# A change to a kernel

A Trainium2 kernel in raw Bass for eight cores. Each change is traced through the code before it is run; then its result is given, and at the end why.

## The inputs

From the reference program:

~~~python
kernel_name = 'mk_macaron_d1_jaxref_1024_85dbb9'
def setup_inputs(seed: int = 0):
    np.random.seed(seed)
    _w = jnp.asarray
    def _L0_attn_setup():
        import jax, jax.numpy as jnp
        import numpy as np
        key = jax.random.key(seed)
        kx, kt = jax.random.split(key)
        b, n, d = (4, 4096, 1024)
        x = jax.random.normal(kx, (b, n, d), dtype=jnp.float32)
        t = jax.random.normal(kt, (n, d), dtype=jnp.float32)
        return {'x': x, 't': t}
    _L0_attn_in = _L0_attn_setup()
    def _L0_ffn_setup():
        import jax, jax.numpy as jnp
        import numpy as np
        DIM = 1024
        HIDDEN = 3072
        SCALE = 1.0 / 127.0
        def _dequant(w_int, dtype):
            return w_int.astype(dtype) * jnp.asarray(SCALE, dtype)
        key = jax.random.key(seed)
        k_x, k_g, k_u, k_d = jax.random.split(key, 4)
        x = jax.random.normal(k_x, (4, 2048, DIM), dtype=jnp.float32)
        w_gate = jax.random.randint(k_g, (HIDDEN, DIM), -127, 128, dtype=jnp.int32)
        w_up = jax.random.randint(k_u, (HIDDEN, DIM), -127, 128, dtype=jnp.int32)
        w_down = jax.random.randint(k_d, (DIM, HIDDEN), -127, 128, dtype=jnp.int32)
        return {'x': x, 'w_gate': w_gate, 'w_up': w_up, 'w_down': w_down}
    _L0_ffn_in = _L0_ffn_setup()
    _d = {
        "L0_attn_x": _L0_attn_in["x"],
        "L0_attn_t": _L0_attn_in["t"],
        "L0_ffn_w_gate": _L0_ffn_in["w_gate"],
        "L0_ffn_w_up": _L0_ffn_in["w_up"],
        "L0_ffn_w_down": _L0_ffn_in["w_down"],
    }
    _x0 = _d["L0_attn_x"]
    _d["L0_attn_x"] = jax.random.normal(jax.random.fold_in(jax.random.key(seed), 1), (8, 8192, 1024), dtype=_x0.dtype)
    del _x0
    return _d
~~~

## The kernel

This version passes the check below. Parts that the changes do not touch are left out, as marked.

~~~python
import contextlib
import math
import numpy as np
import ml_dtypes
import concourse.bass as bass
import concourse.mybir as mybir
from concourse.bass_utils import run_bass_kernel_spmd
F32 = mybir.dt.float32
BF16 = mybir.dt.bfloat16
I32 = mybir.dt.int32
AF = mybir.ActivationFunctionType
ALU = mybir.AluOpType
SEQ, DIM, HID, KLEN = 8192, 1024, 3072, 4096
P = 128
SCALE = float(np.float32(1.0 / 127.0))
EPS = 1e-5
MAGIC = 0x5F3759DF
NTILE = SEQ // P
NBLK = NTILE // 4
NCH = DIM // P
NHT = HID // P
# ... lines 22 to 28 stand in the diff
def _host_constants():
    p = np.arange(P)
    n1p = 2 * (p & 63) + (p >> 6)
    s = np.arange(NS)
# ... lines 33 to 38 stand in the diff
    a = 2 * np.pi * np.outer(n, n) / P
    c_w = np.concatenate([np.cos(a), np.sin(a)], axis=1)
    th = 2 * np.pi * (s[:, None, None] + 0.5) * (n[None, :, None] + 128 * np.arange(64)[None, None, :]) / NFFT
# ... lines 42 to 48 stand in the diff
    def up(self, ins):
        ins.then_inc(self.sem, 1)
        self.n += 1
class Kernel:
    def __init__(self):
# ... lines 54 to 60 stand in the diff
        self.out_h = d("out", [NTILE, P, DIM], F32, kind="ExternalOutput").ap()
        self.s_w = {k: d("s_w" + k, [P, NHT * DIM], BF16, kind="Internal").ap() for k in "gud"}
        self.s_that = d("s_that", [NGRP, P, 2 * NS * P], BF16, kind="Internal").ap()
        self.s_x1 = d("s_x1", [NGRP, P, 64, P], BF16, kind="Internal").ap()
        self.s_win = d("s_win", [NGRP, P, 64, P], BF16, kind="Internal").ap()
        self.s_x2 = d("s_x2", [NTILE, P, DIM], BF16, kind="Internal").ap()
        self.place()
    def at(self, name, cols, dtype, off):
        size = cols * (2 if dtype == BF16 else 4)
        assert off % 64 == 0 and off >= 17408 and off + size <= 229368, (name, off, size)
        return self.nc.alloc_sbuf_tensor_at(name, [P, cols], dtype, offset=off).ap()
    def place(self):
        self.w = {"g": self.at("wg_sb", NHT * DIM, BF16, 17408),
                  "u": self.at("wu_sb", NHT * DIM, BF16, 66560),
                  "d": self.at("wd_sb", NHT * DIM, BF16, 115712)}
        self.hid = self.at("hid", NHT * 512, BF16, 164864)
        self.xb = [self.at("xb0", 4 * DIM, BF16, 203776), self.at("xb1", 4 * DIM, BF16, 189440)]
        self.lnout = [self.at(f"lnout{i}", DIM, BF16, 197632 + 2048 * i) for i in range(3)]
        self.res = [self.at(f"res{i}", 512, F32, 197632 + 2048 * i) for i in range(3)]
        self.ln = self.at("ln", 4 * DIM, BF16, 211968)
        self.xnT = self.at("xnT", NCH * 512, BF16, 220160)
        self.bst = [self.at("bst0", 4 * 12, F32, 228352), self.at("bst1", 4 * 12, F32, 228544)]
        self.mv = [self.at("mv0", 8, F32, 228736), self.at("mv1", 8, F32, 228800)]
# ... lines 84 to 100 stand in the diff
        self.wi = self.at("wi_sb", 2 * P, BF16, 226496)
    def build(self):
        nc = self.nc
        with contextlib.ExitStack() as st:
            self.pair = [st.enter_context(nc.psum_tensor(f"pair{i}", [P, 1024], F32)) for i in range(4)]
            self.pb = [self.pair[i // 2][:, (i % 2) * 512:(i % 2 + 1) * 512] for i in range(8)]
# ... lines 107 to 117 stand in the diff
            self.fs = {}
# ... lines 119 to 132 stand in the diff
                block.vector(self.vector_program)
                block.scalar(self.scalar_program)
                block.gpsimd(self.gpsimd_program)
                block.sync(self.sync_program)
        return nc
    def gpsimd_program(self, g):
# ... lines 139 to 154 stand in the diff
        for i in range(2, NBLK):
            g.wait_ge(s["x1_out"], 64 * (i - 1))
            g.wait_ge(s["l2"], 4 * (i - 1))
            self.load_x(g, i)
        for grp in range(NGRP):
            if grp == 0:
                g.wait_ge(s["x1_out"], 64 * NBLK)
                g.wait_ge(s["down"], 8 * NBLK)
# ... lines 163 to 167 left out
            for q in range(4):
                g.wait_ge(self.c_x2, I2E * grp + 4 * (q + 1))
                g.dma_start(out=self.s_x2.rearrange("j p d -> p j d")[:, 16 * q:16 * q + 16, grp * P:(grp + 1) * P],
                            in_=self.x1[:, 16 * q * P:16 * (q + 1) * P].rearrange("p (j c) -> p j c", j=16)
                            ).then_inc(self.x2_out[q], 16)
    def load_x(self, g, i):
        g.dma_start(out=self.xb[i % 2].rearrange("p (j c) -> p j c", j=4),
                    in_=self.xw[4 * i:4 * i + 4, :, :].rearrange("j p c -> p j c")
                    ).then_inc(self.fs["f1"]["x_in%d" % (i % 2)], 16)
    def cast_weight(self, g, k, q):
        n = NHT * DIM // WCH
# ... lines 179 to 194 stand in the diff
        s = self.fs["f3"]
        for slot in range(3):
            sy.wait_ge(s["o%d" % slot], 16 * ((8 * NBLK - slot + 2) // 3))
    def transposes(self, sy, tag, i):
        s = self.fs[tag]
        xt = self.xnT.rearrange("p (c s) -> p c s", c=NCH)
        if i:
            sy.wait_ge(s["up"], NHT * i)
        for k in range(4):
            sy.wait_ge(s["ln"], 4 * i + k + 1)
            sy.dma_start_transpose(xt[:, :, k * P:(k + 1) * P], self.ln[:, k * DIM:(k + 1) * DIM]
                                   ).then_inc(s["tr"], 16)
    def ffn_sync(self, sy, tag):
        s = self.fs[tag]
        f1 = tag == "f1"
        if not f1:
            sy.wait_ge(self.c_i2, I2E * NGRP)
            self.load_x2(sy, 0)
            self.transposes(sy, tag, 0)
            n = NHT * DIM // WCH
            for q in range(WCH):
                if q == 3:
                    for piece in range(4):
                        sy.wait_ge(self.x2_out[piece], 16 * NGRP)
# ... lines 219 to 221 left out
        for i in range(NBLK):
            if f1 and i:
                self.store_ln2(sy, i - 1)
            if f1 and i == 1:
                n = NHT * DIM // WCH
                for k in "gud":
                    for q in range(WCH):
                        sy.wait_ge(self.w_in[k][q], 16)
                        sy.dma_start(out=self.s_w[k][:, q * n:(q + 1) * n], in_=self.w[k][:, q * n:(q + 1) * n]
                                     ).then_inc(self.w_dump, 16)
            if i + 1 < NBLK:
                self.transposes(sy, tag, i + 1)
            if f1 and i == NBLK - 1:
                sy.wait_ge(s["up"], NHT * NBLK)
# ... lines 236 to 246 stand in the diff
                if not f1:
                    sy.wait_ge(s["ev"], m + 1)
                    sy.dma_start(out=self.out_h[4 * i + k // 2, :, (k % 2) * 512:(k % 2 + 1) * 512],
# ... lines 250 to 257 stand in the diff
                     in_=self.s_x2[4 * i:4 * i + 4, :, :].rearrange("j p d -> p j d")).then_inc(self.fs["f3"]["x_in%d" % (i % 2)], 16)
    def store_ln2(self, sy, i):
        s = self.fs["f1"]
        for k in range(4):
            m = 4 * i + k
            sy.wait_ge(s["l2"], m + 1)
            sy.dma_start(out=self.s_win.rearrange("g p j c -> p j g c")[:, m, :, :],
# ... lines 265 to 289 stand in the diff
        n = NHT * DIM // WCH
        sy.wait_ge(self.c_s2, S2E * NGRP)
# ... lines 292 to 352 stand in the diff
        w_in = self.w_in if f1 else self.w_back
        wg = self.w["g"].rearrange("p (h c q) -> p h c q", h=NHT, c=NCH)
        wu = self.w["u"].rearrange("p (h c q) -> p h c q", h=NHT, c=NCH)
        wd = self.w["d"].rearrange("p (h d) -> p h d", h=NHT)
        xt = self.xnT.rearrange("p (c s) -> p c s", c=NCH)
# ... lines 358 to 370 stand in the diff
            for ht in range(NHT):
                n = i * NHT + ht
                q = ht % 2
                if i == 0 and ht % 6 == 0:
                    t.wait_ge(w_in["g"][ht // 6], 16)
                if n >= 2:
                    t.wait_ge(s["silu"], n - 1)
                for c in range(NCH):
                    ins = t.matmul(pg[q][:, :], wg[:, ht, c, :], xt[:, c, :], start=(c == 0), stop=(c == NCH - 1))
                ins.then_inc(s["gate"], 1)
# ... lines 381 to 384 left out
                for c in range(NCH):
                    ins = t.matmul(pu[q][:, :], wu[:, ht, c, :], xt[:, c, :], start=(c == 0), stop=(c == NCH - 1))
                ins.then_inc(s["up"], 1)
            for k in range(8):
                m = 8 * i + k
                tt, dh = k // 2, k % 2
                if m >= 4:
                    t.wait_ge(s["ev"], m - 3)
                for hc in range(NHT):
                    if i == 0 and k == 0 and hc % 6 == 0:
                        t.wait_ge(w_in["d"][hc // 6], 16)
                    if k == 0 and hc == NHT - 2:
                        t.wait_ge(s["hid"], NHT * (i + 1))
# ... lines 398 to 451 stand in the diff
            pb = self.pb[4 + e % 4]
            if e >= 4:
                t.wait_ge(self.c_x2, I2E * grp + e - 3)
            for jq in range(4):
                for l in (0, 1):
                    n1 = 2 * (4 * e + jq) + l
                    ins = t.matmul(pb[64 * l:64 * l + 64, jq * P:(jq + 1) * P], hv[:, n1, :], zv[0:NR, n1, :],
                                   start=True, stop=True, tile_position=(0, 64 * l))
            ins.then_inc(self.c_i2, 1)
# ... lines 461 to 479 stand in the diff
        for grp in range(NGRP):
# ... lines 481 to 500 stand in the diff
        b = self.bst[which][:, 12 * k:12 * k + 12]
        st.up(v.bn_stats(b[:, 0:6], x[:, k * DIM:k * DIM + 512]))
# ... lines 503 to 513 stand in the diff
        st.up(v.tensor_scalar(y.bitcast(I32), y.bitcast(I32), -1, MAGIC, ALU.mult, ALU.add))
        for _ in range(3):
            v.wait_ge(self.vs, st.n)
            st.up(v.tensor_mul(tmp, y, y))
            v.wait_ge(self.vs, st.n)
            st.up(v.scalar_tensor_tensor(tmp, tmp, -0.5, vv, ALU.mult, ALU.mult))
            v.wait_ge(self.vs, st.n)
            st.up(v.scalar_tensor_tensor(y, tmp, 1.5, y, ALU.add, ALU.mult))
        v.wait_ge(self.vs, st.n)
    def apply(self, v, out, x, which, k):
        return v.tensor_scalar(out, x[:, k * DIM:(k + 1) * DIM], self.mv[which][:, 2 * k:2 * k + 1],
                               self.rs[which][:, k:k + 1], ALU.subtract, ALU.mult)
    def first_norm(self, v, tag, st):
        s = self.fs[tag]
# ... lines 528 to 530 left out
        self.rsqrt(v, st, 0)
        for k in range(4):
            self.apply(v, self.ln[:, k * DIM:(k + 1) * DIM], self.xb[0], 0, k).then_inc(s["ln"], 1)
    def ffn_vector(self, v, tag, st):
        s = self.fs[tag]
        f1 = tag == "f1"
        def ln2(i, k):
            m = 4 * i + k
            if m >= 3:
                v.wait_ge(s["o%d" % (m % 3)], 16 * (m // 3))
            self.apply(v, self.lnout[m % 3][:, :], self.xb[i % 2], 1, k).then_inc(s["l2"], 1)
        for i in range(NBLK):
            xn = self.xb[(i + 1) % 2]
            for ht in range(NHT):
# ... lines 545 to 547 left out
                v.wait_ge(s["up"], n + 1)
                v.tensor_mul(h, h, self.pb[2 + ht % 2][:, :]).then_inc(s["hid"], 1)
                if f1 and i and ht == 0:
                    self.rsqrt(v, st, 1)
                if f1 and i and 1 <= ht <= 4:
                    ln2(i - 1, ht - 1)
                if i + 1 < NBLK:
# ... lines 555 to 558 left out
                    if ht == 18:
                        self.rsqrt(v, st, 0)
                        v.wait_ge(s["tr"], 64 * (i + 1))
                    if 19 <= ht <= 22:
                        k = ht - 19
                        self.apply(v, self.ln[:, k * DIM:(k + 1) * DIM], xn, 0, k).then_inc(s["ln"], 1)
            x = self.xb[i % 2]
            for k in range(8):
                m = 8 * i + k
                xh = x[:, k * 512:(k + 1) * 512]
                v.wait_ge(s["down"], m + 1)
                if f1:
                    v.scalar_tensor_tensor(xh, self.pb[4 + k % 4][:, :], 0.5 * SCALE * SCALE, xh,
                                           ALU.mult, ALU.add).then_inc(s["ev"], 1)
# ... lines 573 to 641 stand in the diff
            s.wait_ge(self.x2_out[q], 16 * NGRP)
        self.ffn_scalar(s, "f3")
    def ffn_scalar(self, sc, tag):
        s = self.fs[tag]
        for n in range(NBLK * NHT):
            ht = n % NHT
# ... lines 648 to 670 stand in the diff
    if "nc" not in _NC:
        _NC["nc"] = Kernel().build()
# ... lines 673 to 683 stand in the diff
    base.update(_host_constants())
    in_maps = []
    for c in range(8):
        m = dict(base)
        m["xw"] = np.ascontiguousarray(tokens(x[c].astype(np.float32), 64).reshape(NTILE, P, DIM))
        in_maps.append(m)
    res = run_bass_kernel_spmd(_NC["nc"], in_maps, core_ids=list(range(8)))
    outs = []
    for c in range(8):
        o = res.results[c]["out"].reshape(64, 2, 64, DIM)
        outs.append(o.transpose(2, 0, 1, 3).reshape(SEQ, DIM))
    return np.stack(outs, axis=0).astype(np.float32)
~~~

## The check

Each version is built for the chip and then run in the instruction-level simulator with its race detector on. The run must end, and the outputs must be finite and agree with the reference within bounds. A version can fail by a data race, a semaphore race, a deadlock, NaN or inf, wrong values, a read of memory that it has not written, or a refusal by the build. The simulator fills memory that was never written with NaN and refuses most reads of bytes that still belong to an earlier tile.

## Change 1, to the kernel above

~~~diff
--- before.py
+++ after.py
@@ -22,7 +22,9 @@
 NGRP = NCH
 NFFT, NS, NR = 12288, 48, 96
 S1E = P // 8
-S2E = NS // 4
+S2E = 12
+NCK = 4
+CKW = 32 * 2 * NS
 I1E = P // 8
 I2E = 16
 WCH = 4
@@ -33,6 +35,7 @@
     n = np.arange(P)
     ang = 2 * np.pi * np.outer(p & 63, s + 0.5) / NR
     c_f = np.concatenate([np.cos(ang), -np.sin(ang)], axis=1)
+    c_t = c_f[64 * (p >> 6) + (p & 31)]
     g = np.exp(-2j * np.pi * (n1p[:, None, None] * (s[None, :, None] + 0.5) / NFFT
                               + n1p[:, None, None] * n[None, None, :] / P))
     c_g = np.stack([g.real, g.imag], axis=2)
@@ -42,7 +45,7 @@
     c_h = np.zeros((P, P, 64))
     c_h[0:NS], c_h[NS:NR] = (2.0 / NFFT) * np.cos(th), (-2.0 / NFFT) * np.sin(th)
     return {k: np.ascontiguousarray(v.reshape(P, -1)).astype(ml_dtypes.bfloat16)
-            for k, v in (("c_f", c_f), ("c_g", c_g), ("c_w", c_w), ("c_h", c_h))}
+            for k, v in (("c_f", c_f), ("c_t", c_t), ("c_g", c_g), ("c_w", c_w), ("c_h", c_h))}
 class Step:
     def __init__(self, sem):
         self.sem, self.n = sem, 0
@@ -54,7 +57,7 @@
         nc = self.nc = bass.Bass("TRN2", target_bir_lowering=False)
         d = nc.dram_tensor
         self.xw = d("xw", [NTILE, P, DIM], F32, kind="ExternalInput").ap()
-        self.tw = d("tw", [NGRP, 2, 32, 64 * P], F32, kind="ExternalInput").ap()
+        self.tw = d("tw", [NGRP, P, 64 * 64], F32, kind="ExternalInput").ap()
         self.w_h = {k: d("w" + k, [P, NHT * DIM], I32, kind="ExternalInput").ap() for k in "gud"}
         self.c_in = {k: d(k, list(v.shape), BF16, kind="ExternalInput").ap()
                      for k, v in _host_constants().items()}
@@ -84,17 +87,17 @@
         self.rs = [self.at("rs0", 4, F32, 228864), self.at("rs1", 4, F32, 228928)]
         self.var = [self.at("var0", 4, F32, 228992), self.at("var1", 4, F32, 229056)]
         self.tmp = [self.at("tmp0", 4, F32, 229120), self.at("tmp1", 4, F32, 229184)]
-        self.tg = self.at("tg_sb", NS * 2 * P, BF16, 115712)
-        self.tf = self.at("tf_sb", NR, BF16, 140288)
-        self.twin = self.at("twin", 64 * P, BF16, 140480)
-        self.tB = self.at("tB", P * 3 * NS, BF16, 156864)
-        self.tX = [self.at(f"tX{i}", 2048, BF16, 193792 + 4096 * i) for i in (0, 1)]
+        self.tg = self.at("tg_sb", NS * 2 * P, BF16, 103424)
+        self.tf = self.at("tf_sb", NR, BF16, 128000)
+        self.twin = self.at("twin", 64 * 64, BF16, 128192)
+        self.tB = self.at("tB", P * 3 * NS, BF16, 136384)
+        self.tX = self.at("tX", P * 2 * NS, BF16, 173248)
         self.g = self.at("g_sb", NS * 2 * P, BF16, 17408)
         self.f = self.at("f_sb", NR, BF16, 41984)
         self.B = self.at("B", P * 3 * NS, BF16, 42176)
         self.win = self.at("win", 64 * P, BF16, 79040)
-        self.T = [self.at(f"T{i}", 2048, BF16, 95424 + 4096 * i) for i in range(3)]
-        self.pq = [self.at("pq0", 2048, BF16, 115904), self.at("pq1", 2048, BF16, 120000)]
+        self.T = [self.at(f"T{i}", CKW, BF16, 95424 + 2 * CKW * i) for i in range(3)]
+        self.q = self.at("q", CKW, BF16, 113856)
         self.Z = self.at("Z", P * P, BF16, 124096)
         self.x1 = self.at("x1", 64 * P, BF16, 156864)
         self.yh = self.at("yh", 3 * NS * P + 64 * P, BF16, 173248)
@@ -107,11 +110,11 @@
             def sem(name):
                 return st.enter_context(nc.semaphore(name))
             self.vs = sem("vec_step")
-            self.tc_in, self.t_in = sem("tc_in"), sem("t_in")
+            self.tc_in, self.tg_in, self.t_in = sem("tc_in"), sem("tg_in"), sem("t_in")
             self.t_s1, self.t_s1v, self.t_s1s = sem("t_s1"), sem("t_s1v"), sem("t_s1s")
             self.t_neg, self.c_neg = sem("t_neg"), sem("c_neg")
             self.t_s2, self.t_s2v, self.t_s2s = sem("t_s2"), sem("t_s2v"), sem("t_s2s")
-            self.th_out = [sem("th_out0"), sem("th_out1")]
+            self.th_out = sem("th_out")
             self.w_in = {k: [sem(f"w{k}_in{q}") for q in range(WCH)] for k in "gud"}
             self.w_back = {k: [sem(f"w{k}_back{q}") for q in range(WCH)] for k in "gud"}
             self.w_dump = sem("w_dump")
@@ -119,14 +122,14 @@
             for t in ("f1", "f3"):
                 self.fs[t] = {k: sem(t + k) for k in (
                     "x_in0", "x_in1", "ln", "tr", "gate", "up", "silu", "hid", "down", "ev",
-                    "o0", "o1", "o2", "x1_out", "l2")}
+                    "o0", "o1", "o2", "x1_out", "l2", "last")}
             self.c_cst, self.c_hw = sem("c_cst"), sem("c_hw")
             self.win_in, self.x1_in = sem("win_in"), sem("x1_in")
             self.x2_out = [sem(f"x2_out{q}") for q in range(4)]
             self.th_in = [sem(f"th_in{i}") for i in range(3)]
-            self.c_s1, self.c_b = sem("c_s1"), sem("c_b")
+            self.c_s1, self.c_bs, self.c_bv = sem("c_s1"), sem("c_bs"), sem("c_bv")
             self.c_s2, self.c_x, self.c_mul = sem("c_s2"), sem("c_x"), sem("c_mul")
-            self.c_i1, self.c_zv, self.c_zs = sem("c_i1"), sem("c_zv"), sem("c_zs")
+            self.c_i1, self.c_z = sem("c_i1"), sem("c_z")
             self.c_i2, self.c_x2 = sem("c_i2"), sem("c_x2")
             with nc.Block() as block:
                 block.tensor(self.tensor_program)
@@ -139,16 +142,16 @@
         s = self.fs["f1"]
         for grp in range(NGRP):
             if grp:
-                g.wait_ge(self.t_s1, S1E * grp)
-            for l in (0, 1):
-                g.dma_start(out=self.twin[64 * l:64 * l + 32, :], in_=self.tw[grp, l, :, :]).then_inc(self.t_in, 16)
+                g.wait_ge(self.t_s1, 8 * grp)
+            g.dma_start(out=self.twin[:, :], in_=self.tw[grp, :, :]).then_inc(self.t_in, 16)
             if grp == 0:
                 self.load_x(g, 0)
             if grp < WCH:
                 self.cast_weight(g, "g", grp)
-                self.cast_weight(g, "u", grp)
-        for half in (0, 1):
-            g.wait_ge(self.th_out[half], 16 * 3 * NGRP)
+                if grp < WCH - 1:
+                    self.cast_weight(g, "u", grp)
+        g.wait_ge(self.th_out, 16 * NGRP)
+        self.cast_weight(g, "u", WCH - 1)
         self.load_x(g, 1)
         for q in range(WCH):
             self.cast_weight(g, "d", q)
@@ -179,16 +182,14 @@
         g.dma_start(out=self.w[k][:, q * n:(q + 1) * n], in_=self.w_h[k][:, q * n:(q + 1) * n]
                     ).then_inc(self.w_in[k][q], 16)
     def sync_program(self, sy):
-        sy.dma_start(out=self.tg[:, :], in_=self.c_in["c_g"][:, :]).then_inc(self.tc_in, 16)
-        sy.dma_start(out=self.tf[:, :], in_=self.c_in["c_f"][:, :]).then_inc(self.tc_in, 16)
-        for grp in range(NGRP):
-            for ck in range(6):
-                sy.wait_ge(self.t_s2v, 6 * grp + ck + 1)
-                sy.wait_ge(self.t_s2s, 6 * grp + ck + 1)
-                sy.dma_start(out=self.s_that[grp, :, ck * 2048:(ck + 1) * 2048], in_=self.tX[ck % 2][:, :]
-                             ).then_inc(self.th_out[ck % 2], 16)
-            if grp == 0:
+        sy.dma_start(out=self.tf[:, :], in_=self.c_in["c_t"][:, :]).then_inc(self.tc_in, 16)
+        sy.dma_start(out=self.tg[:, :], in_=self.c_in["c_g"][:, :]).then_inc(self.tg_in, 16)
+        for grp in range(NGRP):
+            if grp == 1:
                 self.transposes(sy, "f1", 0)
+            sy.wait_ge(self.t_s2v, S2E // 2 * (grp + 1))
+            sy.wait_ge(self.t_s2s, S2E // 2 * (grp + 1))
+            sy.dma_start(out=self.s_that[grp, :, :], in_=self.tX[:, :]).then_inc(self.th_out, 16)
         self.ffn_sync(sy, "f1")
         self.conv_sync(sy)
         self.ffn_sync(sy, "f3")
@@ -236,11 +237,20 @@
                 sy.wait_ge(self.w_dump, 16 * 3 * WCH)
                 sy.dma_start(out=self.g[:, :], in_=self.c_in["c_g"][:, :]).then_inc(self.c_cst, 16)
                 sy.dma_start(out=self.f[:, :], in_=self.c_in["c_f"][:, :]).then_inc(self.c_cst, 16)
+                for slot in range(3):
+                    sy.wait_ge(s["o%d" % slot], 16 * ((4 * (NBLK - 1) - slot + 2) // 3))
+                sy.dma_start(out=self.win[:, 0:60 * P], in_=self.s_win[0, :, 0:60, :].rearrange("p j c -> p (j c)")
+                             ).then_inc(self.win_in, 16)
             for k in range(8):
                 m = 8 * i + k
                 if f1 and k % 2 == 1:
                     j = 4 * i + k // 2
                     sy.wait_ge(s["ev"], m + 1)
+                    if i == NBLK - 1:
+                        sy.wait_ge(s["l2"], j + 1)
+                        sy.dma_start(out=self.s_win.rearrange("g p j c -> p j g c")[:, j, :, :],
+                                     in_=self.ln[:, (k // 2) * DIM:(k // 2 + 1) * DIM].rearrange(
+                                         "p (g c) -> p g c", g=NGRP)).then_inc(s["last"], 16)
                     sy.dma_start(out=self.s_x1.rearrange("g p j c -> p j g c")[:, j, :, :],
                                  in_=self.xb[i % 2][:, (k // 2) * DIM:(k // 2 + 1) * DIM].rearrange(
                                      "p (g c) -> p g c", g=NGRP)).then_inc(s["x1_out"], 16)
@@ -250,8 +260,6 @@
                                  in_=self.res[m % 3][:, :]).then_inc(s["o%d" % (m % 3)], 16)
             if not f1 and i + 2 < NBLK:
                 self.load_x2(sy, i + 2)
-        if f1:
-            self.store_ln2(sy, NBLK - 1)
     def load_x2(self, sy, i):
         sy.wait_ge(self.x2_out[i // 4], 16 * NGRP)
         sy.dma_start(out=self.xb[i % 2].rearrange("p (j d) -> p j d", j=4),
@@ -265,25 +273,23 @@
                          in_=self.lnout[m % 3].rearrange("p (g c) -> p g c", g=NGRP)).then_inc(s["o%d" % (m % 3)], 16)
     def conv_sync(self, sy):
         s = self.fs["f1"]
-        for slot in range(3):
-            sy.wait_ge(s["o%d" % slot], 16 * ((4 * NBLK - slot + 2) // 3))
-        self.load_win(sy, 0)
+        sy.wait_ge(s["last"], 64)
+        sy.dma_start(out=self.win[:, 60 * P:], in_=self.s_win[0, :, 60:64, :].rearrange("p j c -> p (j c)")
+                     ).then_inc(self.win_in, 16)
         sy.wait_ge(s["down"], 8 * NBLK)
         sy.wait_ge(s["tr"], 64 * NBLK)
-        for ck in range(3):
-            self.load_that(sy, 0, ck)
+        for n in range(3):
+            self.load_that(sy, n)
         sy.dma_start(out=self.yh[:, 3 * NS * P:], in_=self.c_in["c_h"][:, :]).then_inc(self.c_hw, 16)
         sy.dma_start(out=self.wi[:, :], in_=self.c_in["c_w"][:, :]).then_inc(self.c_hw, 16)
         sy.wait_ge(self.c_s1, S1E)
         self.load_win(sy, 1)
         for grp in range(NGRP):
-            for ck in range(3, 6):
-                sy.wait_ge(self.c_mul, 6 * grp + ck - 2)
-                self.load_that(sy, grp, ck)
-            if grp + 1 < NGRP:
-                for ck in range(3):
-                    sy.wait_ge(self.c_mul, 6 * grp + ck + 4)
-                    self.load_that(sy, grp + 1, ck)
+            for ck in range(NCK):
+                n = NCK * grp + ck
+                if n + 3 < NCK * NGRP:
+                    sy.wait_ge(self.c_mul, n + 1)
+                    self.load_that(sy, n + 3)
             if grp + 2 < NGRP:
                 sy.wait_ge(self.c_s1, S1E * (grp + 2))
                 self.load_win(sy, grp + 2)
@@ -292,61 +298,68 @@
         for q in range(WCH):
             sy.dma_start(out=self.w["g"][:, q * n:(q + 1) * n], in_=self.s_w["g"][:, q * n:(q + 1) * n]
                          ).then_inc(self.w_back["g"][q], 16)
-        sy.wait_ge(self.c_mul, 6 * NGRP)
+        sy.wait_ge(self.c_mul, NCK * NGRP)
         for q in range(WCH):
             sy.dma_start(out=self.w["u"][:, q * n:(q + 1) * n], in_=self.s_w["u"][:, q * n:(q + 1) * n]
                          ).then_inc(self.w_back["u"][q], 16)
     def load_win(self, sy, grp):
         sy.dma_start(out=self.win[:, :], in_=self.s_win[grp, :, :, :].rearrange("p j c -> p (j c)")
                      ).then_inc(self.win_in, 16)
-    def load_that(self, sy, grp, ck):
-        sy.dma_start(out=self.T[ck % 3][:, :], in_=self.s_that[grp, :, ck * 2048:(ck + 1) * 2048]
-                     ).then_inc(self.th_in[ck % 3], 16)
+    def load_that(self, sy, n):
+        grp, ck = n // NCK, n % NCK
+        sy.dma_start(out=self.T[n % 3][:, :], in_=self.s_that[grp, :, ck * CKW:(ck + 1) * CKW]
+                     ).then_inc(self.th_in[n % 3], 16)
     def tensor_program(self, t):
-        t.wait_ge(self.tc_in, 32)
+        t.wait_ge(self.tc_in, 16)
         for grp in range(NGRP):
             self.t_group_tensor(t, grp)
         self.ffn_tensor(t, "f1")
         t.wait_ge(self.c_cst, 32)
-        self.s1_tensor(t, 0)
+        for e in range(S1E):
+            self.s1_unit(t, 0, e)
         t.wait_ge(self.c_hw, 32)
         for grp in range(NGRP):
             self.s2_tensor(t, grp)
-            if grp + 1 < NGRP:
-                self.s1_tensor(t, grp + 1)
-            self.inverse_tensor(t, grp)
+            for e in range(I1E):
+                self.i1_unit(t, grp, e)
+                if grp + 1 < NGRP:
+                    self.s1_unit(t, grp + 1, e)
+            self.i2_tensor(t, grp)
         self.ffn_tensor(t, "f3")
     def t_group_tensor(self, t, grp):
         winv = self.twin.rearrange("p (j c) -> p j c", j=64)
         Bv = self.tB.rearrange("p (a k c) -> p a k c", a=3, c=P)
         gv = self.tg.rearrange("p (s a q) -> p s a q", s=NS, a=2)
-        t.wait_ge(self.t_in, 32 * (grp + 1))
-        for e in range(S1E):
-            pb = self.pair[2 + e % 2]
-            u = S1E * grp + e
+        t.wait_ge(self.t_in, 16 * (grp + 1))
+        for u in range(8):
+            half = [self.pair[2 * (u % 2)], self.pair[2 * (u % 2) + 1]]
             if u >= 2:
-                t.wait_ge(self.t_s1s if e % 2 == 0 else self.t_s1v, (u - 2) // 2 + 1)
-            for c in range(8 * e, 8 * e + 8):
-                o = (c % 8 // 4) * 512 + c % 4 * NR
-                for l in (0, 1):
-                    ins = t.matmul(pb[64 * l:64 * l + 64, o:o + NR], winv[64 * l:64 * l + 32, :, c],
-                                   self.tf[64 * l:64 * l + 32, :], start=True, stop=True,
-                                   tile_position=(64 * l, 64 * l))
+                t.wait_ge(self.t_s1s, 8 * grp + u - 1)
+                t.wait_ge(self.t_s1v, 8 * grp + u - 1)
+            elif grp:
+                t.wait_ge(self.t_s2s, S2E // 2 * (grp - 1) + 5 + u)
+                t.wait_ge(self.t_s2v, S2E // 2 * (grp - 1) + 5 + u)
+            for c in range(8):
+                o = (c // 4) * 512 + c % 4 * NR
+                for h in (0, 1):
+                    for l in (0, 1):
+                        r = 64 * l + 32 * h
+                        ins = t.matmul(half[h][64 * l:64 * l + 64, o:o + NR], winv[r:r + 32, :, 8 * u + c],
+                                       self.tf[r:r + 32, :], start=True, stop=True, tile_position=(r, 64 * l))
             ins.then_inc(self.t_s1, 1)
+        if grp == 0:
+            t.wait_ge(self.tg_in, 16)
         for e in range(S2E):
-            u = S2E * grp + e
             if e in (0, 3):
                 t.wait_ge(self.t_neg, 2 * grp + (1 if e == 0 else 2))
-            if u >= 2:
-                t.wait_ge(self.t_s2s if e % 2 == 0 else self.t_s2v, (u - 2) // 2 + 1)
-            self.s2_matmuls(t, self.pair[e % 2], gv, Bv, e).then_inc(self.t_s2, 1)
-    def s2_matmuls(self, t, pb, gv, Bv, e):
-        for sq in range(4):
-            k = 4 * e + sq
-            o = pb[:, 256 * sq:256 * sq + 256]
-            t.matmul(o, gv[:, k, 0, :], Bv[:, 1:3, k, :], start=True, stop=False)
-            ins = t.matmul(o, gv[:, k, 1, :], Bv[:, 0:2, k, :], start=False, stop=True)
-        return ins
+            if e >= 4:
+                t.wait_ge(self.t_s2s if e % 2 == 0 else self.t_s2v, S2E // 2 * grp + (e - 4) // 2 + 1)
+            for sq in range(4):
+                k = 4 * e + sq
+                o = self.pair[e % 4][:, 256 * sq:256 * sq + 256]
+                t.matmul(o, gv[:, k, 0, :], Bv[:, 1:3, k, :], start=True, stop=False)
+                ins = t.matmul(o, gv[:, k, 1, :], Bv[:, 0:2, k, :], start=False, stop=True)
+            ins.then_inc(self.t_s2, 1)
     def ffn_tensor(self, t, tag):
         s = self.fs[tag]
         f1 = tag == "f1"
@@ -358,13 +371,10 @@
         hid = self.hid.rearrange("p (h s) -> p h s", h=NHT)
         pg, pu, pd = self.pb[0:2], self.pb[2:4], self.pb[4:8]
         if f1:
-            t.wait_ge(self.t_s1s, S1E // 2 * NGRP)
-            t.wait_ge(self.t_s1v, S1E // 2 * NGRP)
             t.wait_ge(self.t_s2s, S2E // 2 * NGRP)
             t.wait_ge(self.t_s2v, S2E // 2 * NGRP)
         else:
-            t.wait_ge(self.c_zs, 12 * NGRP)
-            t.wait_ge(self.c_zv, 4 * NGRP)
+            t.wait_ge(self.c_z, I1E * NGRP)
             t.wait_ge(self.c_x2, I2E * NGRP)
         for i in range(NBLK):
             t.wait_ge(s["tr"], 64 * (i + 1))
@@ -398,54 +408,65 @@
                     ins = t.matmul(pd[k % 4][:, :], hid[:, hc, tt * P:(tt + 1) * P],
                                    wd[:, hc, dh * 512:(dh + 1) * 512], start=(hc == 0), stop=(hc == NHT - 1))
                 ins.then_inc(s["down"], 1)
-    def s1_tensor(self, t, grp):
+    def s1_unit(self, t, grp, e):
         winv = self.win.rearrange("p (j c) -> p j c", j=64)
-        t.wait_ge(self.win_in, 16 * (grp + 1))
-        if grp == 0:
-            t.wait_ge(self.fs["f1"]["ev"], 8 * NBLK)
-        if grp >= 2:
-            t.wait_ge(self.c_x2, I2E * (grp - 1))
-        for e in range(S1E):
-            pb = self.pair[2 + e % 2]
-            if e >= 2:
-                t.wait_ge(self.c_b, S1E * grp + e - 1)
-            for c in range(8 * e, 8 * e + 8):
-                o = (c % 8 // 4) * 512 + c % 4 * NR
-                for l in (0, 1):
-                    ins = t.matmul(pb[64 * l:64 * l + 64, o:o + NR], winv[64 * l:64 * l + 64, :, c],
-                                   self.f[64 * l:64 * l + 64, :], start=True, stop=True,
-                                   tile_position=(64 * l, 64 * l))
-            ins.then_inc(self.c_s1, 1)
+        if e == 0:
+            t.wait_ge(self.win_in, 16 * (grp + 2))
+            if grp == 0:
+                t.wait_ge(self.fs["f1"]["ev"], 8 * NBLK)
+            else:
+                t.wait_ge(self.c_x2, I2E * (grp - 1))
+        pb = self.pair[2 + e % 2]
+        if e >= 2:
+            self.wait_b(t, grp, e - 2)
+        for c in range(8 * e, 8 * e + 8):
+            o = (c % 8 // 4) * 512 + c % 4 * NR
+            for l in (0, 1):
+                ins = t.matmul(pb[64 * l:64 * l + 64, o:o + NR], winv[64 * l:64 * l + 64, :, c],
+                               self.f[64 * l:64 * l + 64, :], start=True, stop=True,
+                               tile_position=(64 * l, 64 * l))
+        ins.then_inc(self.c_s1, 1)
+    def wait_b(self, eng, grp, e):
+        if e < 10:
+            eng.wait_ge(self.c_bs, 10 * grp + e + 1)
+        else:
+            eng.wait_ge(self.c_bv, 6 * grp + e - 9)
     def s2_tensor(self, t, grp):
         Bv = self.B.rearrange("p (a k c) -> p a k c", a=3, c=P)
         gv = self.g.rearrange("p (s a q) -> p s a q", s=NS, a=2)
         for e in range(S2E):
-            if e in (0, 3):
+            if e in (0, 2):
                 t.wait_ge(self.c_neg, 2 * grp + (1 if e == 0 else 2))
             if e >= 2:
                 t.wait_ge(self.c_x, S2E * grp + e - 1)
-            self.s2_matmuls(t, self.pair[e % 2], gv, Bv, e).then_inc(self.c_s2, 1)
-    def inverse_tensor(self, t, grp):
+            c0 = 64 * (e // 6)
+            for sq in range(8):
+                k = 8 * (e % 6) + sq
+                o = self.pair[e % 2][:, 128 * sq:128 * sq + 128]
+                t.matmul(o, gv[:, k, 0, :], Bv[:, 1:3, k, c0:c0 + 64], start=True, stop=False)
+                ins = t.matmul(o, gv[:, k, 1, :], Bv[:, 0:2, k, c0:c0 + 64], start=False, stop=True)
+            ins.then_inc(self.c_s2, 1)
+    def i1_unit(self, t, grp, e):
+        pb = self.pair[e % 2]
+        if e % 4 == 0:
+            t.wait_ge(self.c_mul, NCK * grp + e // 4 + 1)
+        if e < 2:
+            t.wait_ge(self.c_x, S2E * (grp + 1))
+        else:
+            t.wait_ge(self.c_z, I1E * grp + e - 1)
+        for cq in range(8):
+            a = 3 * NS * (8 * e + cq)
+            o = pb[:, cq * P:(cq + 1) * P]
+            t.matmul(o, self.yh[:, a + NS:a + NS + P], self.wi[:, 0:P], start=True, stop=False)
+            ins = t.matmul(o, self.yh[:, a:a + P], self.wi[:, P:2 * P], start=False, stop=True)
+        ins.then_inc(self.c_i1, 1)
+    def i2_tensor(self, t, grp):
         hv = self.yh[0:NR, 3 * NS * P:].rearrange("p (n q) -> p n q", n=P)
         zv = self.Z.rearrange("p (n c) -> p n c", c=P)
-        t.wait_ge(self.c_mul, 6 * (grp + 1))
-        for e in range(I1E):
-            pb = self.pair[e % 2]
-            if e >= 2:
-                if (e - 2) % 4 == 3:
-                    t.wait_ge(self.c_zv, 4 * grp + (e - 1) // 4)
-                else:
-                    t.wait_ge(self.c_zs, 12 * grp + (e - 1) - (e - 1) // 4)
-            for cq in range(8):
-                c = 8 * e + cq
-                o = pb[:, cq * P:(cq + 1) * P]
-                t.matmul(o, self.yh[:, 3 * NS * c + NS:3 * NS * c + NS + P], self.wi[:, 0:P], start=True, stop=False)
-                ins = t.matmul(o, self.yh[:, 3 * NS * c:3 * NS * c + P], self.wi[:, P:2 * P], start=False, stop=True)
-            ins.then_inc(self.c_i1, 1)
-        t.wait_ge(self.c_zs, 12 * (grp + 1))
-        t.wait_ge(self.c_zv, 4 * (grp + 1))
+        t.wait_ge(self.c_z, I1E * (grp + 1))
         if grp + 1 < NGRP:
-            t.wait_ge(self.c_b, S1E * (grp + 2))
+            self.wait_b(t, grp + 1, S1E - 2)
+            self.wait_b(t, grp + 1, S1E - 1)
         else:
             t.wait_ge(self.c_x2, I2E * grp)
         for e in range(I2E):
@@ -461,19 +482,17 @@
     def vector_program(self, v):
         st = Step(self.vs)
         for grp in range(NGRP):
-            for e in range(1, S1E, 2):
-                v.wait_ge(self.t_s1, S1E * grp + e + 1)
-                self.s1_copy(v.tensor_copy, self.tB, e).then_inc(self.t_s1v, 1)
-            v.wait_ge(self.t_s1v, S1E // 2 * (grp + 1))
-            v.wait_ge(self.t_s1s, S1E // 2 * (grp + 1))
+            for u in range(8):
+                v.wait_ge(self.t_s1, 8 * grp + u + 1)
+                self.s1_copy(v.tensor_copy, self.tB, 8 + u, self.pair[2 * (u % 2) + 1]).then_inc(self.t_s1v, 1)
+            v.wait_ge(self.t_s1v, 8 * (grp + 1))
+            v.wait_ge(self.t_s1s, 8 * (grp + 1))
             self.negate(v, self.tB, self.t_neg)
+            if grp:
+                v.wait_ge(self.th_out, 16 * grp)
             for e in range(1, S2E, 2):
-                ck = e // 2
-                u = 3 * grp + ck // 2
                 v.wait_ge(self.t_s2, S2E * grp + e + 1)
-                if u:
-                    v.wait_ge(self.th_out[ck % 2], 16 * u)
-                self.s2_copy(v.tensor_copy, self.tx_slots(e), e).then_inc(self.t_s2v, 1)
+                self.tx_copy(v.tensor_copy, e).then_inc(self.t_s2v, 1)
             if grp == 0:
                 self.first_norm(v, "f1", st)
         self.ffn_vector(v, "f1", st)
@@ -481,20 +500,18 @@
             self.conv_vector(v, grp, st)
         self.first_norm(v, "f3", st)
         self.ffn_vector(v, "f3", st)
-    def s1_copy(self, copy, B, e):
+    def s1_copy(self, copy, B, e, pb):
         return copy(B[:, NS * P:].rearrange("p (k b c) -> p k b c", k=NR, c=4)[:, :, 2 * e:2 * e + 2, :],
-                    self.pair[2 + e % 2].rearrange("p (b w) -> p b w", b=2)[:, :, 0:4 * NR].rearrange(
-                        "p b (c k) -> p k b c", c=4))
+                    pb.rearrange("p (b w) -> p b w", b=2)[:, :, 0:4 * NR].rearrange("p b (c k) -> p k b c", c=4))
     def negate(self, v, B, sem):
         for a, b in ((0, 12 * P), (12 * P, NS * P)):
             v.tensor_scalar(B[:, a:b], B[:, 2 * NS * P + a:2 * NS * P + b], -1.0, None, ALU.mult).then_inc(sem, 1)
     def i1_copy(self, copy, e):
         return copy(self.Z[0:NR, :].rearrange("p (n c) -> p n c", c=P)[:, :, 8 * e:8 * e + 8],
                     self.pair[e % 2][0:NR, :].rearrange("p (c n) -> p n c", c=8))
-    def s2_copy(self, copy, out, e):
-        return copy(out, self.pair[e % 2].rearrange("p (s r c) -> p c r s", s=4, r=2))
-    def tx_slots(self, e):
-        return self.tX[e // 2 % 2].rearrange("p (c r s) -> p c r s", c=P, r=2)[:, :, :, 4 * (e % 2):4 * (e % 2) + 4]
+    def tx_copy(self, copy, e):
+        tv = self.tX.rearrange("p (c r s) -> p c r s", c=P, r=2)
+        return copy(tv[:, :, :, 4 * e:4 * e + 4], self.pair[e % 4].rearrange("p (s r c) -> p c r s", s=4, r=2))
     def planes(self):
         return self.yh[:, 0:3 * NS * P].rearrange("p (c a s) -> p c a s", c=P, a=3)
     def tile_stats(self, v, st, x, which, k):
@@ -503,11 +520,11 @@
         st.up(v.bn_stats(b[:, 6:12], x[:, k * DIM + 512:(k + 1) * DIM]))
         v.wait_ge(self.vs, st.n)
         st.up(v.bn_aggr(self.mv[which][:, 2 * k:2 * k + 2], b))
-    def rsqrt(self, v, st, which):
-        mv = self.mv[which].rearrange("p (k two) -> p k two", two=2)
-        vv, y, tmp = self.var[which], self.rs[which], self.tmp[which]
+    def rsqrt(self, v, st, which, k0=0, k1=4):
+        mv = self.mv[which].rearrange("p (k two) -> p k two", two=2)[:, k0:k1, :]
+        vv, y, tmp = (t[:, k0:k1] for t in (self.var[which], self.rs[which], self.tmp[which]))
         v.wait_ge(self.vs, st.n)
-        st.up(v.tensor_scalar(vv[:, :], mv[:, :, 1], 1.0, EPS, ALU.mult, ALU.add))
+        st.up(v.tensor_scalar(vv, mv[:, :, 1], 1.0, EPS, ALU.mult, ALU.add))
         v.wait_ge(self.vs, st.n)
         st.up(v.tensor_single_scalar(y.bitcast(I32), vv.bitcast(I32), 1, ALU.logical_shift_right))
         v.wait_ge(self.vs, st.n)
@@ -573,69 +590,70 @@
                     if k % 2 == 1:
                         v.wait_ge(s["ev"], m + 1)
                         self.tile_stats(v, st, x, 1, k // 2)
+                        if i == NBLK - 1:
+                            tt = k // 2
+                            self.rsqrt(v, st, 1, tt, tt + 1)
+                            self.apply(v, self.ln[:, tt * DIM:(tt + 1) * DIM], x, 1, tt).then_inc(s["l2"], 1)
                 else:
                     if m >= 3:
                         v.wait_ge(s["o%d" % (m % 3)], 16 * (m // 3))
                     v.scalar_tensor_tensor(self.res[m % 3][:, :], self.pb[4 + k % 4][:, :], 0.5 * SCALE * SCALE, xh,
                                            ALU.mult, ALU.add).then_inc(s["ev"], 1)
-        if f1:
-            self.rsqrt(v, st, 1)
-            for k in range(4):
-                ln2(NBLK - 1, k)
     def conv_vector(self, v, grp, st):
+        yv = self.planes()
+        Q = self.q.rearrange("p (c r s) -> p c r s", c=32, r=2)
         if grp == 0:
             v.wait_ge(self.fs["f1"]["x1_out"], 64 * NBLK)
             v.wait_ge(self.fs["f1"]["down"], 8 * NBLK)
-            for slot in range(3):
-                v.wait_ge(self.fs["f1"]["o%d" % slot], 16 * ((4 * NBLK - slot + 2) // 3))
-            v.wait_ge(self.c_b, S1E)
-            self.negate(v, self.B, self.c_neg)
-        Pt, Qt = (t.rearrange("p (c r s) -> p c r s", c=P, r=2) for t in self.pq)
-        yv = self.planes()
-        for ck in range(6):
-            n = 6 * grp + ck
-            sl = slice(8 * ck, 8 * ck + 8)
-            X = yv[:, :, 1:3, sl]
-            T = self.T[ck % 3].rearrange("p (c r s) -> p c r s", c=P, r=2)
-            v.wait_ge(self.c_x, S2E * grp + 2 * (ck + 1))
-            v.wait_ge(self.th_in[ck % 3], 16 * (2 * grp + ck // 3 + 1))
+            v.wait_ge(self.fs["f1"]["last"], 64)
+            self.last_units(v, 0)
+        for ck in range(NCK):
+            n = NCK * grp + ck
+            cs = slice(32 * ck, 32 * ck + 32)
+            T = self.T[n % 3].rearrange("p (c r s) -> p c r s", c=32, r=2)
+            if ck % 2 == 0:
+                v.wait_ge(self.c_x, S2E * grp + 6 * (ck // 2 + 1))
+            v.wait_ge(self.th_in[n % 3], 16 * (n // 3 + 1))
             if n:
                 v.wait_ge(self.c_mul, n)
-            v.tensor_mul(Pt, X, T)
-            v.tensor_mul(Qt[:, :, 0, :], X[:, :, 0, :], T[:, :, 1, :])
-            st.up(v.tensor_mul(Qt[:, :, 1, :], X[:, :, 1, :], T[:, :, 0, :]))
+            v.tensor_mul(Q[:, :, 0, :], yv[:, cs, 1, :], T[:, :, 1, :])
+            st.up(v.tensor_mul(Q[:, :, 1, :], yv[:, cs, 2, :], T[:, :, 0, :]))
             v.wait_ge(self.vs, st.n)
-            v.tensor_sub(yv[:, :, 1, sl], Pt[:, :, 0, :], Pt[:, :, 1, :])
-            st.up(v.tensor_add(yv[:, :, 2, sl], Qt[:, :, 0, :], Qt[:, :, 1, :]))
+            st.up(v.tensor_mul(T, yv[:, cs, 1:3, :], T))
             v.wait_ge(self.vs, st.n)
-            v.tensor_scalar(yv[:, :, 0, sl], yv[:, :, 2, sl], -1.0, None, ALU.mult).then_inc(self.c_mul, 1)
+            v.tensor_sub(yv[:, cs, 1, :], T[:, :, 0, :], T[:, :, 1, :])
+            st.up(v.tensor_add(yv[:, cs, 2, :], Q[:, :, 0, :], Q[:, :, 1, :]))
+            v.wait_ge(self.vs, st.n)
+            v.tensor_scalar(yv[:, cs, 0, :], yv[:, cs, 2, :], -1.0, None, ALU.mult).then_inc(self.c_mul, 1)
         if grp + 1 < NGRP:
-            v.wait_ge(self.c_b, S1E * (grp + 2))
-            self.negate(v, self.B, self.c_neg)
-        for e in range(3, I1E, 4):
-            v.wait_ge(self.c_i1, I1E * grp + e + 1)
-            self.i1_copy(v.tensor_copy, e).then_inc(self.c_zv, 1)
+            self.last_units(v, grp + 1)
         v.wait_ge(self.x1_in, 16 * (grp + 1))
         for e in range(I2E):
             v.wait_ge(self.c_i2, I2E * grp + e + 1)
             xs = self.x1[:, e * 512:(e + 1) * 512]
             v.tensor_add(xs, xs, self.pb[4 + e % 4][:, :]).then_inc(self.c_x2, 1)
+    def last_units(self, v, grp):
+        for e in range(10, S1E):
+            v.wait_ge(self.c_s1, S1E * grp + e + 1)
+            self.s1_copy(v.tensor_copy, self.B, e, self.pair[2 + e % 2]).then_inc(self.c_bv, 1)
+        v.wait_ge(self.c_bv, 6 * (grp + 1))
+        v.wait_ge(self.c_bs, 10 * (grp + 1))
+        self.negate(v, self.B, self.c_neg)
     def scalar_program(self, s):
         for grp in range(NGRP):
-            for e in range(0, S1E, 2):
-                s.wait_ge(self.t_s1, S1E * grp + e + 1)
-                self.s1_copy(s.copy, self.tB, e).then_inc(self.t_s1s, 1)
+            for u in range(8):
+                s.wait_ge(self.t_s1, 8 * grp + u + 1)
+                self.s1_copy(s.copy, self.tB, u, self.pair[2 * (u % 2)]).then_inc(self.t_s1s, 1)
+            if grp:
+                s.wait_ge(self.th_out, 16 * grp)
             for e in range(0, S2E, 2):
-                ck = e // 2
-                u = 3 * grp + ck // 2
                 s.wait_ge(self.t_s2, S2E * grp + e + 1)
-                if u:
-                    s.wait_ge(self.th_out[ck % 2], 16 * u)
-                self.s2_copy(s.copy, self.tx_slots(e), e).then_inc(self.t_s2s, 1)
-        for half in (0, 1):
-            s.wait_ge(self.th_out[half], 16 * 3 * NGRP)
+                self.tx_copy(s.copy, e).then_inc(self.t_s2s, 1)
+        s.wait_ge(self.th_out, 16 * NGRP)
         self.ffn_scalar(s, "f1")
-        self.s1_scalar(s, 0)
+        s.wait_ge(self.w_dump, 16 * 3 * WCH)
+        for e in range(10):
+            self.s1_unit_scalar(s, 0, e)
         for grp in range(NGRP):
             self.conv_scalar(s, grp)
         for q in range(4):
@@ -648,23 +666,22 @@
             sc.wait_ge(s["gate"], n + 1)
             sc.activation(self.hid[:, ht * 512:(ht + 1) * 512], self.pb[ht % 2][:, :], AF.Silu, scale=SCALE
                           ).then_inc(s["silu"], 1)
-    def s1_scalar(self, s, grp):
-        if grp == 0:
-            s.wait_ge(self.w_dump, 16 * 3 * WCH)
-        for e in range(S1E):
-            s.wait_ge(self.c_s1, S1E * grp + e + 1)
-            self.s1_copy(s.copy, self.B, e).then_inc(self.c_b, 1)
+    def s1_unit_scalar(self, s, grp, e):
+        s.wait_ge(self.c_s1, S1E * grp + e + 1)
+        self.s1_copy(s.copy, self.B, e, self.pair[2 + e % 2]).then_inc(self.c_bs, 1)
     def conv_scalar(self, s, grp):
         yv = self.planes()
         for e in range(S2E):
+            c0, k0 = 64 * (e // 6), 8 * (e % 6)
             s.wait_ge(self.c_s2, S2E * grp + e + 1)
-            self.s2_copy(s.copy, yv[:, :, 1:3, 4 * e:4 * e + 4], e).then_inc(self.c_x, 1)
-        if grp + 1 < NGRP:
-            self.s1_scalar(s, grp + 1)
+            s.copy(yv[:, c0:c0 + 64, 1:3, k0:k0 + 8],
+                   self.pair[e % 2].rearrange("p (s r c) -> p c r s", s=8, r=2)).then_inc(self.c_x, 1)
         for e in range(I1E):
-            if e % 4 != 3:
-                s.wait_ge(self.c_i1, I1E * grp + e + 1)
-                self.i1_copy(s.copy, e).then_inc(self.c_zs, 1)
+            s.wait_ge(self.c_i1, I1E * grp + e + 1)
+            s.copy(self.Z[0:NR, :].rearrange("p (n c) -> p n c", c=P)[:, :, 8 * e:8 * e + 8],
+                   self.pair[e % 2][0:NR, :].rearrange("p (c n) -> p n c", c=8)).then_inc(self.c_z, 1)
+            if grp + 1 < NGRP and e < 10:
+                self.s1_unit_scalar(s, grp + 1, e)
 _NC = {}
 def kernel(L0_attn_x, L0_attn_t, L0_ffn_w_gate, L0_ffn_w_up, L0_ffn_w_down):
     x = np.asarray(L0_attn_x)
@@ -673,11 +690,11 @@
     def tokens(a, n2):
         return a.reshape(n2, 64, 2, DIM).transpose(1, 2, 0, 3)
     t = tokens(np.asarray(L0_attn_t, dtype=np.float32), 32)
-    t = t.reshape(64, 2, 32, NGRP, P).transpose(3, 1, 2, 0, 4)
+    t = t.reshape(64, 2, 32, NGRP, 2, 64).transpose(3, 1, 4, 2, 0, 5)
     wt = [np.asarray(w, dtype=np.int32).reshape(NHT, P, NCH, P).transpose(3, 0, 2, 1)
           for w in (L0_ffn_w_gate, L0_ffn_w_up)]
     wd = np.asarray(L0_ffn_w_down, dtype=np.int32).reshape(DIM, NHT, P).transpose(2, 1, 0)
-    base = {"tw": np.ascontiguousarray(t.reshape(NGRP, 2, 32, 64 * P)),
+    base = {"tw": np.ascontiguousarray(t.reshape(NGRP, P, 64 * 64)),
             "wg": np.ascontiguousarray(wt[0].reshape(P, -1)),
             "wu": np.ascontiguousarray(wt[1].reshape(P, -1)),
             "wd": np.ascontiguousarray(wd.reshape(P, -1))}
~~~

### Trace

1. Hunks in order.
   - Constants: S2E is 12; NCK=4, CKW=3072, `c_t` and `c_h` feed the inputs; `tw` becomes [NGRP, P, 4096].
   - `place()`: `tg`, `tf`, `twin`, `tB`, `tX` move; `T` is 3 x 6144 B; `q` replaces `pq`.
   - Semaphores: `tg_in`, a single `th_out`, `last`, `c_bs`/`c_bv`, `c_z`.
   - gpsimd and sync: one `twin` DMA per group, the last `u` quarter cast later, one `tX` store per group.
   - `ffn_sync`: early load of `win[:, 0:60 * P]`, last-block LN stores through `self.ln`.
   - `conv_sync`: tail of `win`, `T` as a ring over n.
   - Tensor: four row tiles in the t stage over pairs 0-3; `s1_unit`, `i1_unit`, `i2_tensor`; s2 works on 8 frequencies by 64 channels.
   - Vector and scalar: copies redistributed, chunks of 32 channels, per-tile `rsqrt`.

2. t-stage space. `tg` 103424+24576=128000, `tf` to 128192, `twin` to 136384, `tB` to 173248, `tX` to 197824. Does a weight cast land on live bytes? `wu` quarter 3 is 103424..115712 and is cast after `g.wait_ge(self.th_out, 16 * NGRP)`. Quarters 0-2 end at 103424. `wd` and `xb1` (189440) also come after that wait, and `hid` is written after the scalar engine's own `th_out` wait. No overlap in time.

3. t-stage matmuls. r is 0, 32, 64 or 96, with output at partitions 64l. The two h tiles go to different pairs, and the two l tiles to different quadrants, so the Trainium skill's warning on row tiles sharing a bank is respected: the collision is per bank and quadrant. Data order: `tw` partition is 64l+32h+n2, and `c_t` depends on p&31, which matches. Unit u of half h is channel block 8h+u; scalar copies u and vector copies 8+u.

4. t-stage PSUM reuse. u=0 in group 1 waits for 5 on both s2 counters, covering e=8 and e=9 (pairs 0, 1); u=1 waits for 6. s2 e=0 waits `t_neg`, which follows 8 copies on each side; e=4 waits for scalar's e=0. Negation splits at k=12, and four k per e puts e=3 first in the second half, so `e in (0, 3)` is right here. `tX` is rewritten only after `th_out` 16*grp.

5. Sync at grp 1 waits for `ln` before storing `tX`. Could that lock? Vector runs `first_norm` after its group-0 copies, and neither depends on the later store. The group-0 store was already issued. It proceeds.

6. Last f1 block. The o waits are 16*20 for each slot: 60 stores, m=0..59, all issued by `store_ln2(14)` at the latest. `win` lies at 79040..95424 inside `wu`, free after `up` and `w_dump`. `self.ln` is overwritten after `down`, which follows the tensor engine's wait on `tr` 1024, so the transposes have read it. `l2` goes from 60 to 64 and `last` reaches 64. The `rsqrt` slice [tt:tt+1] waits for the `bn_aggr` step.

7. Conv space: `T` 95424..113856, `q` to 120000, `Z` from 124096. `win_in`: group 0 counts 32, group 1 counts 48, matching `16 * (grp + 2)`. The removed vector waits on o are recovered through sync's o waits, `win_in` and `c_s1`; `x1_out` and `last` still precede the negation. `c_h` covers part of `ln`, read by the `last` stores, which sync awaits.

8. Deadlock in the interleaving. Tensor runs i1 e then s1 e; scalar runs the i1 copy then the s1 copy for e below 10; vector takes units 10-15 after the fourth `c_mul`. s1 e=12 waits for vector unit 10, which needs only `c_s1` 11 of that group. `T`: n=3 is loaded after `c_mul` 1. No cycle appears. `i2_tensor` waits for c_bv units 14 and 15, so pairs 2 and 3 are free.

9. s2 in the convolution: is plane 0 ready? `negate` splits at `(0, 12 * P), (12 * P, NS * P)`, with one `c_neg` per part. Now `k = 8 * (e % 6) + sq`, so e=0 takes k 0..7 and e=1 takes k 8..15. The wait reads `if e in (0, 2):`. At e=1 only `c_neg` >= 2*grp+1 has been required, yet `Bv[:, 0:2, k, c0:c0 + 64]` reads plane 0 at k=12..15, which the second negation writes.
   Does another wait order it? `if e >= 2` skips e=1. For grp >= 1, `i2_tensor` of the previous group waits on `c_x2`, whose adds follow both negations on vector's in-order queue, so those groups are covered. For grp=0 only `c_cst`, `win_in`, `ev`, `wait_b` and `c_hw` precede, and none follows the second negation. Group 0 has an unordered write and read of `B` bytes.

10. `i1_unit`: which columns does it read? For channel c, `self.yh[:, a + NS:a + NS + P]` covers offsets 48..175 of a channel 144 wide, so it takes 32 columns of plane 0 of channel c+1. At e=3, cq=7, c is 31 and the read touches channel 32, offsets 0..31. The only chunk wait is `c_mul` >= 4*grp+1, from e=0.
   Vector's chunk 1 writes that plane: `v.tensor_scalar(yv[:, cs, 0, :], ...)` with cs 32..63, ending in `c_mul` 4*grp+2. Does anything order the two? `c_z` concerns only scalar's `Z` copies; `c_x` precedes the multiplies; the s1 waits at e<=3 concern `win_in`, `c_x2` and `c_bs`, and none of them follows chunk 1; vector's chunk 1 waits for `c_mul`, `th_in`, `c_x` and its own `vs` steps, not for tensor's e=3. So the write and the read are unordered.
   The same holds at e=7 (c=63 against channel 64) and e=11 (c=95 against 96), in each of 8 groups. The old code waited for all six chunks first.

11. Effect of step 10 on values: the extra 32 stationary columns make output rows 96..127, and scalar copies only `[0:NR, :]`. The numbers may survive, but a same-bytes race remains, which the detector looks for. Step 9's race could also alter the values used.

12. Remaining places. `wg` comes back after `c_s2` 96, so `g` and `B` are dead. `wu` comes back after `c_mul` 32, which covers `T` and the start of `q`. s2's 128 columns by 8 fill one pair with no bank crossing.

13. Ranking: the s2 race in group 0 comes first, then the i1 overrun three times per group. Both are unordered on the printed waits whatever the schedule. No NaN, deadlock or build refusal showed earlier. The forecast is a data race in SBUF.

Verdict before the run: it fails with a data race (chance of passing: 5 in 100).

### Result

The version failed with a data race.

~~~text
RaceCondition: Single-core race (core 0)
READ(B_74) without proper synchronization with prior op WRITE(B_74) which is DVE instruction #1580, but this READ is only synchronized with DVE instructions through #1579.
Prior Instruction I-33936 : DVE TensorScalarPtr out=[dt.bfloat16@B_74_set+1536:[[18432, 128], [1, 4608]]] in=[dt.bfloat16@B_74_set+13824:[[18432, 128], [1, 4608]], -1] op0=AluOpType.mult reverse0=False op1=AluOpType.bypass reverse1=False apply_transpose=False is_tensor_scalar_addr=False is_scalar_tensor_tensor=False is_tensor_tensor_scan=False negate_second_output=False  update:S[c_neg]++1
Current Instruction I-13567 :  PE Matmult out=[dt.float32@pair1_set+512:[[1024, 128], [1, 128]]] in=[dt.bfloat16@B_74_set+1536:[[18432, 128], [6144, 2], [1, 64]], dt.bfloat16@g_sb_72_set+3200:[[12288, 128], [1, 128]]] start_tensor_calc=False stop_tensor_calc=True tile_size=(128, 128) tile_position=(0, 0) 
~~~

## Trying a fix

Step 9 found it: B_74+1536 is plane 0 at k=12, and pair1+512 with g_sb_72+3200 is e=1, sq=4. DVE #1580 is the second negation; #1579 is the first. Unit e=1 needs the second count. Step 10's overrun at e=3, 7, 11 needs the next c_mul.

~~~diff
--- before.py
+++ after.py
@@ -436,5 +436,5 @@
         gv = self.g.rearrange("p (s a q) -> p s a q", s=NS, a=2)
         for e in range(S2E):
-            if e in (0, 2):
+            if e in (0, 1):
                 t.wait_ge(self.c_neg, 2 * grp + (1 if e == 0 else 2))
             if e >= 2:
@@ -449,6 +449,6 @@
     def i1_unit(self, t, grp, e):
         pb = self.pair[e % 2]
-        if e % 4 == 0:
-            t.wait_ge(self.c_mul, NCK * grp + e // 4 + 1)
+        if e in (0, 3, 7, 11):
+            t.wait_ge(self.c_mul, NCK * grp + (e + 1) // 4 + 1)
         if e < 2:
             t.wait_ge(self.c_x, S2E * (grp + 1))
~~~

Unit e=1 now waits for both negations, before its first read at k=12. The i1 waits ask for 1, 2, 3 and 4 chunks at e=0, 3, 7 and 11, so each spill into the next channel follows its write; e=15 spills into c_h, covered by c_hw. The vector chunks need only c_x, th_in and earlier c_mul, so no cycle appears. No buffer or total changes. A second fault in the lines left out remains the main risk. Chance of passing: 84 in 100.

The patched version passed the check.

The patched version passed, so the build, order and values hold in the simulator; it was not run on a chip. The patch cures the fault and keeps the interleaving. Unit e=1 of s2 no longer overlaps the second negation, and i1 units e=3, 7 and 11 no longer overlap the next chunk. No run tested the `i1_unit` hunk alone. "The vector chunks need only c_x, th_in and earlier c_mul" is false: `v.wait_ge(self.vs, st.n)` also holds them. Those counts come from vector's own earlier steps, so they close no cycle.

## Why change 1 failed

The rule comes from the code: `negate` signals `c_neg` once for k 0..11 of plane 0 and once for k 12..47, so the second count must precede the first pass that reads k=12. Before change 1, `k = 4 * e + sq` put that at e=3, where the wait stood. A chip can be harmed: the Trainium skill says engines run in parallel and synchronise only through semaphores. The timing there is not known.

The trace in hindsight. The forecast was right, and step 9 decided it. Two details in other steps were wrong, without effect on the forecast. Step 7 says that `c_h` covers part of `ln`, but `c_h` fills 210112..226496 and so covers all of `ln` at 211968..220160; the waits it names still order the two. Step 10 lists a `c_x` wait for vector's chunk 1, but `if ck % 2 == 0:` puts that wait in chunks 0 and 2 only; the race it names stands on the printed waits.

The failing run settles step 9 only and never reached step 10's second race. The patched version orders both, but its pass does not show that the detector would have reported the second. At e=15, channel 127 runs into the loaded `c_h`, so no further chunk is owed there.

To carry over. When a change alters how many frequencies one loop pass consumes, recompute which pass first touches each separately signalled part of the producer's output and move the wait there. Where an operand runs past the end of its channel, also ask which wait covers the overrun.
